# A change to a kernel

A Trainium2 kernel in Tile for eight cores. Each change is traced through the code before it is run; then its result is given, and at the end why.

## The inputs

From the reference program:

~~~python
kernel_name = 'mk_macaron_d1_jaxref_r4_05bff1'
~~~

The reference program's inputs, by name, type and shape, before any split over the cores:

~~~text
L0_attn_x: bfloat16 [2, 2048, 256]
L0_attn_Wp: bfloat16 [256, 40]
L0_attn_bp: bfloat16 [40]
L0_attn_Wv: bfloat16 [256, 256]
L0_attn_Wo: bfloat16 [256, 256]
L0_ffn_attn_nw: bfloat16 [256]
L0_ffn_attn_nb: bfloat16 [256]
L0_ffn_wg: bfloat16 [256, 8]
L0_ffn_inter_w: bfloat16 [8, 256, 1024]
L0_ffn_inter_b: bfloat16 [8, 1024]
L0_ffn_output_w: bfloat16 [8, 1024, 256]
L0_ffn_output_b: bfloat16 [8, 256]
L0_ffn_res_inter_w: bfloat16 [256, 1024]
L0_ffn_res_inter_b: bfloat16 [1024]
L0_ffn_res_output_w: bfloat16 [1024, 256]
L0_ffn_res_output_b: bfloat16 [256]
L0_ffn_res_coef: bfloat16 [256, 2]
~~~

## The kernel

This version passes the check below. Parts that the changes do not touch are left out, as marked.

~~~python
import concourse.bass as bass
import concourse.tile as tile
from concourse import mybir
F32 = mybir.dt.float32
F16 = mybir.dt.float16
BF16 = mybir.dt.bfloat16
I32 = mybir.dt.int32
U32 = mybir.dt.uint32
ALU = mybir.AluOpType
ACT = mybir.ActivationFunctionType
AX = mybir.AxisListType
GROUPS = [list(range(8))]
# ... lines 13 to 21 left out
class Kernel:
    def __init__(self, tc, ins, outs):
        self.tc, self.nc, self.ins, self.out = tc, tc.nc, ins, outs[0]
    def constants(self, cp):
        nc, ins = self.nc, self.ins
# ... lines 27 to 29 left out
        self.wgc = cp.tile([128, 2, 10], BF16, name="wgc_bf")
        self.colb = cp.tile([128, 20], BF16, name="colb")
        def column(lo, n, name, eng):
            src = ins[name][:] if len(ins[name].shape) == 1 else ins[name][0, :]
# ... lines 34 to 41 left out
        def load(name, shape, src, late=False):
            t = cp.tile(shape, BF16, name=name)
            if late:
                late_loads.append((t, src))
            else:
                nc.sync.dma_start(out=t[:], in_=src)
            return t
        def load_late():
            for t, src in late_loads:
                first = t[0:1, 0:1] if len(t.shape) == 2 else t[0:1, 0, 0:1]
                nc.gpsimd.memset(first, 0.0)
                nc.sync.dma_start(out=t[:], in_=src)
        self.load_late = load_late
# ... lines 55 to 61 stand in the diff
        self.rb2 = load("rb2", [1, 256], ins["L0_ffn_res_output_b"].rearrange("(o n) -> o n", o=1), late=True)
        self.wv = load("wv", [128, 2, 256], ins["L0_attn_Wv"].rearrange("(k p) n -> p k n", p=128), late=True)
        self.wp = load("wp", [128, 2, 40], ins["L0_attn_Wp"].rearrange("(k p) n -> p k n", p=128), late=True)
        self.bp = load("bp", [128, 40], ins["L0_attn_bp"][:].partition_broadcast(128), late=True)
        self.wo = load("wo", [128, 2, 256], ins["L0_attn_Wo"].rearrange("(k p) n -> p k n", p=128), late=True)
        ones = cp.tile([128, 128], F32, name="ones")
        nc.gpsimd.memset(ones[:], 1.0)
        def tile(name, shape, dt=F32, fill=None):
            t = cp.tile(shape, dt, name=name)
            if fill is not None:
                nc.gpsimd.memset(t[:], fill)
            return t
        def select(name, dt, op):
            t = tile(name, [128, 128], dt)
            nc.gpsimd.affine_select(out=t[:], in_=ones[:], compare_op=op, fill=0.0, base=0, pattern=[[1, 128]], channel_multiplier=-1)
# ... lines 77 to 82 stand in the diff
        nc.gpsimd.memset(self.epsr[:, 1:2], 1e-17)
        self.onesb = tile("onesb", [1, 128], BF16, fill=1.0)
        ones256 = tile("ones256", [128, 128], fill=1.0 / 256.0)
        self.rev8 = tile("rev8", [128, 8])
        ramp(self.rev8[:], -1, 8, base=8)
        self.id16 = select("id16", F16, ALU.is_equal)
        self.id32 = select("id32", F32, ALU.is_equal)
        self.zero = tile("zero", [32, 128], fill=0.0)
# ... lines 91 to 96 left out
        self.cols = tile("cols", [128, 20])
        self.myrev = tile("myrev", [128, 1])
        self.bw = tile("bw", [128, 10])
        self.gh = tile("gh", [128, 2, 10], F16)
        self.gl = tile("gl", [128, 2, 10], F16)
        gw = tile("gw", [128, 2, 10])
        w32 = tile("w32", [128, 2, 10])
        bcol = tile("bcol", [128, 2, 128])
        self.mpre = tile("mpre", [32, 4, 128], F16)
        self.wcol = tile("wcol", [128, 1])
        io32 = tile("io32", [32, 32])
# ... lines 108 to 128 stand in the diff
            self.upperi = select("upperi", F32, ALU.is_ge)
            nc.gpsimd.memset(self.row[32:33, :], 0.0)
            nc.gpsimd.memset(self.row[32:33, 128:129], 1.0)
            ramp(self.row[0:32, 129:130], 0, 1, mult=128)
            ramp(self.nrow[:, 129:130], 0, 1, mult=-128)
            ramp(self.g1[32:33, :], 1, 512)
            ramp(io32[:], 1, 32)
            ramp(jcol[:], 0, 1, mult=1)
            self.ones16 = tile("ones16", [128, 1], F16, fill=1.0)
            self.upper16 = select("upper16", F16, ALU.is_gt)
        self.constants_late = constants_late
        def constants_attention():
            self.causal = select("causal", F16, ALU.is_ge)
            for d in range(5):
                nc.gpsimd.memset(wf[:, :, (1 << d):(2 << d)], sum(2.0 ** -k for k in range(d + 1, 6)) / 5.0)
# ... lines 144 to 149 stand in the diff
            nc.vector.tensor_copy(self.myrev[:], self.rev8[:, bass.ds(pid, 1)])
        self.setup_routing = setup_routing
        def setup_blocks():
            mp4 = tile("mp4", [32, 4])
            nc.vector.tensor_scalar(out=mp4[:], in0=io32[:, bass.ds(pid * 4, 4)], scalar1=jcol[:], scalar2=None, op0=ALU.is_gt)
            nc.vector.tensor_copy(self.mpre[:], mp4[:].unsqueeze(2).to_broadcast([32, 4, 128]))
        self.setup_blocks = setup_blocks
        def setup_wcol(ps):
            pw = ps.tile([128, 128], F16, name="pw", tag="sm")
            nc.tensor.transpose(pw[:], wf[:].rearrange("p a f -> p (a f)"), self.id16[:])
            nc.vector.tensor_copy(self.wcol[:], pw[:, 0:1])
        self.setup_wcol = setup_wcol
    def stat_tiles(self, sp):
        self.st = sp.tile([128, 4, 6], F32, name="st")
        self.mv = sp.tile([128, 4, 2], F32, name="mv")
        self.sq = sp.tile([128, 2, 4], F32, name="sq")
# ... lines 166 to 182 stand in the diff
        self.nc.scalar.activation(out=z16[:, i, :], in_=xt[:, i, :], func=ACT.Identity, scale=self.rs[:, e, i:i + 1], bias=self.nms[:, i:i + 1])
    def send_z(self, cc, n, z16, i):
        zv = self.zall[n][:, :].rearrange("(r i p) c -> i p r c", i=4, p=128)
        return cc.remote_dma_broadcast_einops(zv[i], z16[:, i, :], remote_sem=self.sems[3 * n], repeat="R p c -> S p R c", exact_deps=True)
    def front(self, sp, pp, cc, xt):
        nc = self.nc
        z16 = sp.tile([128, 4, 256], F16, name="z16")
        xp = pp.tile([128, 2, 512], BF16, name="xp", tag="tr", bufs=2)
# ... lines 191 to 209 stand in the diff
                for k in range(2):
                    nc.tensor.matmul(lg[:, i, :], lhsT=xs[:, k, i * 128:(i + 1) * 128], rhs=g[:, k, :], start=t == 0 and k == 0, stop=t == 1 and k == 1)
        return z16, lg
    def ffn(self, sp, pp, cc, n, xt, z16, lg, emit):
# ... lines 214 to 216 left out
        mv, rs, nms, cols = self.mv, self.rs, self.nms, self.cols
# ... lines 218 to 221 left out
        else:
            nc.vector.tensor_tensor(out=lgs[:], in0=lg[:], in1=self.lx[:], op=ALU.add)
            nc.vector.tensor_tensor(out=lgs[:], in0=lgs[:], in1=rs_all, op=ALU.mult)
        nc.vector.tensor_tensor(out=lgs[:], in0=lgs[:], in1=self.bw[:].unsqueeze(1).to_broadcast([128, 4, 10]), op=ALU.add)
# ... lines 226 to 228 left out
        rev = self.rev8[:].unsqueeze(1).to_broadcast([128, 4, 8])
        mx8 = mx[:, :, 0:1].to_broadcast([128, 4, 8])
        nc.vector.tensor_tensor(out=oh[:], in0=lgs[:, :, 0:8], in1=mx8, op=ALU.is_equal)
        nc.vector.tensor_tensor(out=oh[:], in0=oh[:], in1=rev, op=ALU.mult)
# ... lines 233 to 244 stand in the diff
            for k in range(2):
                nc.tensor.transpose(zt[:, k, i * 128:(i + 1) * 128], z16[:, i, k * 128:(k + 1) * 128], self.id16[:])
        at16 = sp.tile([128, 2, 512], F16, name="at16")
        def affine(dst, src, k, eng):
            if eng is nc.scalar:
# ... lines 250 to 265 stand in the diff
        nc.tensor.transpose(vt[:], vflat, self.id32[:])
        mt = sp.tile([32, 128], F32, name="mt")
        nc.vector.tensor_scalar(out=mt[:], in0=vt[:], scalar1=self.myrev[0:32, :], scalar2=None, op0=ALU.is_equal)
        cum = sp.tile([32, 128], F32, name="cum")
        nc.vector.tensor_tensor_scan(out=cum[:], data0=mt[:], data1=self.zero[:], initial=0.0, op0=ALU.add, op1=ALU.add)
        res1(1)
# ... lines 272 to 277 stand in the diff
        nc.vector.tensor_scalar(out=g1[0:32, :], in0=self.io16[:], scalar1=pb[:, 0:1], scalar2=None, op0=ALU.is_ge)
        nc.vector.tensor_scalar(out=row[0:32, 128:129], in0=pb[:, 0:1], scalar1=-1.0, scalar2=None, op0=ALU.mult)
# ... lines 280 to 282 left out
        tok = sp.tile([128, 4], U32, name="tok")
        junk = sp.tile([128, 128], F16, name="junk")
# ... lines 285 to 291 stand in the diff
                nc.tensor.matmul(sel[:, u, 0:130], lhsT=g1[0:33, c * 128:(c + 1) * 128], rhs=row[0:33, :], start=True, stop=False)
                nc.tensor.matmul(sel[:, u, 0:130], lhsT=g3[:, c * 128:(c + 1) * 128], rhs=nrow[:], start=False, stop=True)
        for h, sel in enumerate(sels):
            for u in range(2):
                c = 2 * h + u
                nc.vector.tensor_scalar(out=junk[:], in0=sel[:, u, 0:128], scalar1=sel[:, u, 128:129], scalar2=None,
                                        op0=ALU.is_le, op1=ALU.add, accum_out=ct[:, c:c + 1])
                nc.vector.tensor_tensor(out=tok[:, c:c + 1], in0=sel[:, u, 129:130], in1=ct[:, c:c + 1], op=ALU.add)
        cc.wait_inc(s_z, self.inc_z, acquire=[zall[:, :]])
# ... lines 301 to 310 stand in the diff
        oho = sp.tile([128, 4, 8], F16, name="oho")
# ... lines 312 to 317 stand in the diff
        def load_half(h):
            xt_ = pp.tile([128, 2, 256], F16, name="xet", tag="tr", bufs=2)
            for u in range(2):
                for k in range(2):
                    nc.tensor.transpose(xt_[:, k, u * 128:(u + 1) * 128], xe[:, 2 * h + u, k * 128:(k + 1) * 128], self.id16[:])
# ... lines 323 to 335 stand in the diff
            nc.tensor.matmul(po[:, c % 2, :], lhsT=he[:, k, c * 128:(c + 1) * 128], rhs=self.ew2[:, k, :], start=k == 0, stop=k == 7)
        def send_y(po, c):
# ... lines 338 to 357 stand in the diff
        nc.vector.tensor_reduce(out=loc[:], in_=lsel[:], axis=AX.X, op=ALU.add)
        sl = sp.tile([128, 4], F32, name="sl")
        nc.vector.tensor_scalar(out=sl[:], in0=vme[:], scalar1=-512.0, scalar2=4096.0, op0=ALU.mult, op1=ALU.add)
        slot = sp.tile([128, 4], U32, name="slot")
        nc.vector.scalar_tensor_tensor(out=slot[:], in0=loc[:], scalar=511.0, in1=sl[:], op0=ALU.min, op1=ALU.add)
        nc.vector.tensor_reduce(out=mx[:, :, 1], in_=lgs[:, :, 8:10], axis=AX.X, op=ALU.max)
        es = sp.tile([128, 4, 10], F32, name="es")
        nc.vector.tensor_tensor(out=es[:, :, 0:8], in0=lgs[:, :, 0:8], in1=mx8, op=ALU.subtract)
        nc.vector.tensor_tensor(out=es[:, :, 8:10], in0=lgs[:, :, 8:10], in1=mx[:, :, 1:2].to_broadcast([128, 4, 2]), op=ALU.subtract)
        po = pp.tile([128, 2, 256], F32, name="po", bufs=2)
        for m in range(8):
            first(1, m)
            if m > 1:
                for t in range(2):
                    step = 2 * (m - 2) + t
# ... lines 373 to 378 left out
        po = pp.tile([128, 2, 256], F32, name="po", bufs=2)
# ... lines 380 to 383 left out
        cc.wait_inc(s_y, inc_y, acquire=[yall[:, :]])
# ... lines 385 to 388 left out
        sm = sp.tile([128, 4, 2], F32, name="sms")
# ... lines 390 to 392 left out
        hc0 = sp.tile([128, 4], F32, name="hc0")
        wm = sp.tile([128, 4], F32, name="wm")
        nc.vector.scalar_tensor_tensor(out=hc0[:], in0=es[:, :, 8], scalar=0.5, in1=sm[:, :, 1], op0=ALU.mult, op1=ALU.mult)
        nc.vector.scalar_tensor_tensor(out=wm[:], in0=es[:, :, 9], scalar=0.5, in1=sm[:, :, 1], op0=ALU.mult, op1=ALU.mult)
        nc.vector.tensor_tensor(out=wm[:], in0=wm[:], in1=sm[:, :, 0], op=ALU.mult)
        nc.vector.scalar_tensor_tensor(out=wm[:], in0=loc[:], scalar=512.0, in1=wm[:], op0=ALU.is_lt, op1=ALU.mult)
        bsc = sp.tile([128, 4, 2], F32, name="bsc")
        nc.vector.tensor_scalar(out=bsc[:, :, 0], in0=rs[:, 0, :], scalar1=0.5, scalar2=1.0, op0=ALU.mult, op1=ALU.add)
        nc.vector.scalar_tensor_tensor(out=bsc[:, :, 1], in0=mv[:, :, 0], scalar=-0.5, in1=rs[:, 0, :], op0=ALU.mult, op1=ALU.mult)
# ... lines 402 to 418 stand in the diff
        nc, snd = self.nc, self.snd
        self.normed(self.h16, xt, i, 0)
        ht = pp.tile([128, 2, 128], F16, name="ht", tag="tr", bufs=2)
        for k in range(2):
# ... lines 423 to 429 stand in the diff
            nc.tensor.matmul(pv[:, 0:256], lhsT=hts[:, k, :], rhs=self.wv[:, k, :], start=k == 0, stop=k == 1)
        return pv
    def lead_end(self, sp, pv, i):
        nc, snd = self.nc, self.snd
        lin = sp.tile([128, 40], F32, name="lin", bufs=2)
        nc.vector.tensor_tensor(out=lin[:], in0=pv[:, 256:296], in1=self.bp[:], op=ALU.add)
        src = pv[:, 0:256].rearrange("p (h d) -> p h d", h=8)
        if i % 2 == 0:
            nc.scalar.activation(out=snd[:, :, i, 0:32], in_=src, func=ACT.Copy)
        else:
            nc.vector.tensor_copy(snd[:, :, i, 0:32], src)
        nc.scalar.activation(out=snd[:, :, i, 33:38], in_=lin[:].rearrange("p (h d) -> p h d", h=8), func=ACT.Tanh, scale=0.5)
    def exchange_heads(self, cc):
        snd = self.snd
        s = self.sems[6]
        inc = cc.remote_dma_broadcast_einops(self.rcv[:].rearrange("p (r i) f -> p r (i f)", r=8), snd[:].rearrange("p s i f -> p s (i f)"),
                                             remote_sem=s, rearrange="R P S F -> S P R F")
        cc.wait_inc(s, inc, acquire=[self.rcv[:]])
# ... lines 448 to 472 stand in the diff
        state, psum = {}, {}
        avs = pp.tile([128, 2, 4, 64], F32, name="av")
        def score(n):
            nb, c = chunks[n]
            b, Q = self.order[nb]
# ... lines 478 to 486 stand in the diff
                mm(s[:, 1, 0:384], q0 + 1, 128)
                mm(s[:, 1, 384:512], q0 + 3, 384)
            elif c == "b":
# ... lines 490 to 508 left out
        def values(n):
# ... lines 510 to 523 left out
            for x, (i, lhs, jj) in enumerate(todo):
                nc.tensor.matmul(av[:, i, 0:33], lhsT=lhs, rhs=rcv[:, 16 * b + jj, 0:33], start=first and x == 0,
                                 stop=final and x == len(todo) - 1, skip_group_check=True)
            if final:
                q0 = 16 * b + 4 * Q
                rc = ppool.tile([128, 4, 1], F32, name="rc")
# ... lines 530 to 544 stand in the diff
                    for m, (x, g) in enumerate(terms):
                        for k in range(2):
# ... lines 547 to 553 stand in the diff
                        nc.tensor.transpose(t[:, k, j * 128:(j + 1) * 128], self.wo[:, j, k * 128:(k + 1) * 128], self.idb[:])
                self.wot = sp.tile([128, 2, 256], BF16, name="wot")
                nc.vector.tensor_copy(self.wot[:], t[:])
            else:
                t = pp.tile([128, 2, 10], F32, name="tp")
                for j in range(2):
                    for m, g in enumerate((self.gh, self.gl)):
                        for k in range(2):
                            nc.tensor.matmul(t[:, j, :], lhsT=self.wot[:, k, j * 128:(j + 1) * 128], rhs=g[:, k, :],
# ... lines 563 to 598 stand in the diff
        s = self.sems[7]
        inc = cc.remote_dma_broadcast_einops(self.cr[:].rearrange("p r i d -> p r (i d)"), self.cs[:].rearrange("p (s i) d -> p s (i d)", s=8),
                                             remote_sem=s, rearrange="R P S F -> S P R F")
# ... lines 602 to 634 stand in the diff
        eng = mybir.EngineType
        order = dict(engines={eng.PE, eng.Activation, eng.DVE, eng.Pool})
        self.order = [(0, 3), (0, 0), (0, 2), (0, 1), (1, 0), (1, 3), (1, 1), (1, 2)]
        with tc.sbuf_pool(name="cp", bufs=1) as cp, tc.sbuf_pool(name="sp", bufs=1) as sp:
            self.zall = [nc.dram_tensor("zall%d" % n, [4096, 256], F16) for n in range(2)]
            self.yall = [nc.dram_tensor("yall%d" % n, [4096, 256], F16) for n in range(2)]
            self.vall = [cp.tile([128, 8, 4], F32, name="vall%d" % n) for n in range(2)]
            self.snd = cp.tile([128, 8, 4, 38], F16, name="snd")
            self.rcv = cp.tile([128, 32, 38], F16, name="rcv")
# ... lines 644 to 651 stand in the diff
            self.xs2 = {}
            every = cp.tile([128, 8, 4, 256], BF16, name="every")
            x1 = cp.tile([128, 4, 256], F32, name="x1")
            x2 = cp.tile([128, 4, 256], F32, name="x2")
            self.h16 = cp.tile([128, 4, 256], F16, name="h16")
            self.l16 = cp.tile([128, 4, 256], F16, name="l16")
            fin = cp.tile([128, 4, 256], BF16, name="fin")
            shared = [a[:, :] for a in self.zall + self.yall] + [v[:] for v in self.vall]
            shared += [self.rcv[:], self.cr[:], every[:]]
            with tc.collective(replica_groups=GROUPS, shared_outs=shared, sems=12) as cc:
# ... lines 662 to 667 stand in the diff
                    z16, lg = self.front(sp, pp, cc, self.xbf)
                    pvs = {}
# ... lines 670 to 695 stand in the diff
                        nc.vector.scalar_tensor_tensor(out=fin[:, i, :], in0=me[:, i, :], scalar=wm[:, i:i + 1], in1=base[:, i, :],
                                                       op0=ALU.mult, op1=ALU.add)
                        s = self.sems[8 + i]
                        inc = cc.remote_dma_broadcast_einops(every[:, :, i, :], fin[:, i, :], remote_sem=s, repeat="R p c -> S p R c")
                        cc.wait_inc(s, inc, acquire=[every[:, :, i, :]])
                        (nc.sync if i % 2 == 0 else nc.scalar).dma_start(out=o[:, i, :, :], in_=every[:, :, i, :])
                    self.ffn(sp, pp, cc, 1, x2, z16, lg, emit1)
def kernel(tc, ins, outs):
    Kernel(tc, ins, outs).run()
~~~

## The check

Each version is built for the chip and then run in the instruction-level simulator with its race detector on. The run must end, and the outputs must be finite and agree with the reference within bounds. A version can fail by a data race, a semaphore race, a deadlock, NaN or inf, wrong values, a read of memory that it has not written, or a refusal by the build. The simulator fills memory that was never written with NaN and refuses most reads of bytes that still belong to an earlier tile. Tile gives a tile its slot at its first write; tiles of one tag take their slots in the order in which the code first writes them, while other ready work may be reordered; a deadlock over slots is found when the kernel is built.

## Change 1, to the kernel above

~~~diff
--- before.py
+++ after.py
@@ -55,7 +55,7 @@
         column(12, 8, "L0_ffn_res_inter_b", nc.sync)
         self.rw1 = load("rw1", [128, 2, 1024], ins["L0_ffn_res_inter_w"].rearrange("(k p) n -> p k n", p=128))
         column(4, 8, "L0_ffn_inter_b", nc.sync)
-        self.ew1 = load("ew1", [128, 2, 1024], ins["L0_ffn_inter_w"].rearrange("o (k p) n -> p (o k) n", p=128))
+        self.ew1 = load("ew1", [128, 2, 1024], ins["L0_ffn_inter_w"].rearrange("o (k p) n -> p (o k) n", p=128), late=True)
         self.ew2 = load("ew2", [128, 8, 256], ins["L0_ffn_output_w"].rearrange("o (k p) n -> p (o k) n", p=128), late=True)
         self.eb2 = load("eb2", [128, 256], ins["L0_ffn_output_b"][0, :].partition_broadcast(128), late=True)
         self.rw2 = load("rw2", [128, 8, 256], ins["L0_ffn_res_output_w"].rearrange("(k p) n -> p k n", p=128), late=True)
@@ -77,6 +77,8 @@
             return t
         def ramp(ap, step, n, base=0, mult=0):
             nc.gpsimd.iota(ap, pattern=[[step, n]], base=base, channel_multiplier=mult, allow_small_or_imprecise_dtypes=True)
+        self.fill = cp.tile([128, 512], BF16, name="fill")
+        nc.vector.memset(self.fill[:], 0.5)
         self.idb = select("idb", BF16, ALU.is_equal)
         self.half = tile("half", [128, 4], fill=-0.5)
         self.epsr = tile("epsr", [128, 2], fill=1e-5)
@@ -108,21 +110,33 @@
         jcol = tile("jcol", [32, 1])
         wf = tile("wf", [128, 4, 32], F16)
         def setup_gate(ps):
-            nc.vector.tensor_copy(self.cols[:, 0:4], self.colb[:, 0:4])
-            nc.vector.tensor_copy(w32[:], self.wgc[:])
-            for k in range(2):
+            def scaled(k):
                 nc.vector.tensor_scalar(out=gw[:, k, :], in0=w32[:, k, :], scalar1=self.cols[:, k:k + 1], scalar2=None, op0=ALU.mult)
+            def shifts(k):
                 nc.vector.tensor_copy(bcol[:, k, :], self.cols[:, 2 + k:3 + k].to_broadcast([128, 128]))
-            pm = ps.tile([128, 10], F32, name="pm", tag="sm")
-            for k in range(2):
-                nc.tensor.matmul(pm[:], lhsT=ones256[:], rhs=gw[:, k, :], start=k == 0, stop=k == 1)
-            pmb = ps.tile([128, 10], F32, name="pmb", tag="po", bufs=2)
-            for k in range(2):
-                nc.tensor.matmul(pmb[:], lhsT=bcol[:, k, :], rhs=w32[:, k, :], start=k == 0, stop=k == 1)
-            nc.vector.tensor_tensor(out=gw[:], in0=gw[:], in1=pm[:].unsqueeze(1).to_broadcast([128, 2, 10]), op=ALU.subtract)
-            nc.vector.tensor_copy(self.gh[:], gw[:])
-            nc.vector.tensor_tensor(out=self.gl[:], in0=gw[:], in1=self.gh[:], op=ALU.subtract)
-            nc.vector.tensor_copy(self.bw[:], pmb[:])
+            def step0():
+                nc.vector.tensor_copy(self.cols[:, 0:4], self.colb[:, 0:4])
+                nc.vector.tensor_copy(w32[:], self.wgc[:])
+            def step1():
+                scaled(0)
+                scaled(1)
+                self.pm = ps.tile([128, 10], F32, name="pm", tag="sm")
+                for k in range(2):
+                    nc.tensor.matmul(self.pm[:], lhsT=ones256[:], rhs=gw[:, k, :], start=k == 0, stop=k == 1)
+            def step2():
+                shifts(0)
+                shifts(1)
+                self.pmb = ps.tile([128, 10], F32, name="pmb", tag="po", bufs=2)
+                for k in range(2):
+                    nc.tensor.matmul(self.pmb[:], lhsT=bcol[:, k, :], rhs=w32[:, k, :], start=k == 0, stop=k == 1)
+                self.spin(2)
+            def step3():
+                nc.vector.tensor_tensor(out=gw[:], in0=gw[:], in1=self.pm[:].unsqueeze(1).to_broadcast([128, 2, 10]), op=ALU.subtract)
+                nc.vector.tensor_copy(self.gh[:], gw[:])
+                nc.vector.tensor_tensor(out=self.gl[:], in0=gw[:], in1=self.gh[:], op=ALU.subtract)
+            def step4():
+                nc.vector.tensor_copy(self.bw[:], self.pmb[:])
+            return step0, step1, step2, step3, step4
         self.setup_gate = setup_gate
         def constants_late():
             self.upper = select("upper", F32, ALU.is_gt)
@@ -144,6 +158,8 @@
             nc.gpsimd.memset(wf[:, :, 0:1], 0.0)
             nc.gpsimd.memset(self.snd[:, :, :, 32:33], 1.0)
             nc.gpsimd.memset(self.kf[:, :, 0:1], 1.0)
+            nc.gpsimd.memset(self.kt[:], 0.0)
+            nc.gpsimd.memset(self.qt[:], 0.0)
         self.constants_attention = constants_attention
         def setup_routing():
             nc.vector.tensor_copy(self.cols[:, 4:20], self.colb[:, 4:20])
@@ -166,17 +182,21 @@
         self.rs = sp.tile([128, 2, 4], F32, name="rs")
         self.nms = sp.tile([128, 4], F32, name="nms")
         self.dum = sp.tile([128, 2], F32, name="dum")
-    def stat(self, xt, i):
-        nc = self.nc
-        nc.vector.bn_stats(out=self.st[:, i, :], in_=xt[:, i, :])
-        nc.vector.bn_aggr(out=self.mv[:, i, :], in_=self.st[:, i, :])
-    def rstd(self, lo, hi, e):
+    def bn(self, xt, i):
+        self.nc.vector.bn_stats(out=self.st[:, i, :], in_=xt[:, i, :])
+    def ag(self, i):
+        self.nc.vector.bn_aggr(out=self.mv[:, i, :], in_=self.st[:, i, :])
+    def eps(self, lo, hi, e):
         nc = self.nc
         nc.vector.tensor_scalar(out=self.sq[:, e, lo:hi], in0=self.mv[:, lo:hi, 1], scalar1=self.epsr[:, e:e + 1], scalar2=None, op0=ALU.add)
-        nc.gpsimd.tensor_tensor(out=self.rs[:, e, lo:hi], in0=self.sq[:, e, lo:hi], in1=self.half[:, lo:hi], op=ALU.pow)
+    def pow(self, lo, hi, e):
+        self.nc.gpsimd.tensor_tensor(out=self.rs[:, e, lo:hi], in0=self.sq[:, e, lo:hi], in1=self.half[:, lo:hi], op=ALU.pow)
     def neg_mean(self, lo, hi, e):
         self.nc.vector.scalar_tensor_tensor(out=self.nms[:, lo:hi], in0=self.mv[:, lo:hi, 0], scalar=-1.0, in1=self.rs[:, e, lo:hi],
                                             op0=ALU.mult, op1=ALU.mult)
+    def spin(self, n, cols=512):
+        for _ in range(n):
+            self.nc.tensor.matmul(self.spun[:, 0:cols], lhsT=self.fill[:, 0:128], rhs=self.fill[:, 0:cols], start=True, stop=True)
     def load_table(self, func):
         self.nc.scalar.activation(out=self.dum[:, 1:2], in_=self.dum[:, 0:1], func=func)
     def normed(self, z16, xt, i, e):
@@ -191,19 +211,26 @@
         for i in range(4):
             for k in range(2):
                 nc.tensor.transpose(xp[:, k, i * 128:(i + 1) * 128], xt[:, i, k * 128:(k + 1) * 128], self.idb[:])
+        self.spin(7)
         xs = sp.tile([128, 2, 512], BF16, name="xs")
-        for i in range(4):
-            self.stat(xt, i)
-            self.rstd(i, i + 1, 1)
-            if i > 0:
-                self.neg_mean(i - 1, i, 1)
-        self.neg_mean(3, 4, 1)
+        gate = self.setup_gate(pp)
+        bn, ag, eps, nm = self.bn, self.ag, lambda i: self.eps(i, i + 1, 1), lambda i: self.neg_mean(i, i + 1, 1)
+        pw = lambda i: self.pow(i, i + 1, 1)
+        for f in (lambda: bn(xt, 0), lambda: ag(0), lambda: bn(xt, 1), lambda: eps(0), lambda: ag(1), lambda: bn(xt, 2), lambda: eps(1),
+                  gate[0], lambda: ag(2), gate[1], lambda: eps(2), lambda: nm(0), lambda: bn(xt, 3), gate[2], lambda: ag(3), lambda: nm(1),
+                  lambda: eps(3), lambda: nm(2), gate[3], lambda: nm(3), gate[4]):
+            f()
         for i in range(4):
             self.normed(z16, xt, i, 1)
             if i == 1:
                 nc.scalar.activation(out=xs[:], in_=xp[:], func=ACT.Copy)
-        self.inc_z = sum(self.send_z(cc, 0, z16, i) for i in range(3))
-        self.setup_gate(pp)
+        pw(0)
+        pw(1)
+        pw(2)
+        self.inc_z = self.send_z(cc, 0, z16, 0)
+        pw(3)
+        self.inc_z += self.send_z(cc, 0, z16, 1)
+        self.constants_late()
         lg = pp.tile([128, 4, 10], F32, name="lg", tag="sm")
         for i in range(4):
             for t, g in enumerate((self.gh, self.gl)):
@@ -233,12 +260,10 @@
         vme = sp.tile([128, 4], F32, name="vme")
         nc.vector.tensor_reduce(out=vme[:], in_=oh[:], axis=AX.X, op=ALU.max)
         inc_v = cc.remote_dma_broadcast_einops(vall[:], vme[:], remote_sem=s_v, repeat="R p f -> S p R f")
-        for i in range(3, 4):
+        for i in (2, 3):
             self.inc_z += self.send_z(cc, n, z16, i)
-        self.rstd(0, 4, 0)
         if n == 0:
             self.load_late()
-            self.constants_late()
         cc.wait_inc(s_v, inc_v, acquire=[vall[:]])
         zt = pp.tile([128, 2, 512], F16, name="zt", tag="tr", bufs=2)
         for i in range(4):
@@ -250,16 +275,24 @@
                 nc.scalar.activation(out=dst, in_=src, func=ACT.Identity, scale=cols[:, k:k + 1], bias=cols[:, 2 + k:3 + k])
             else:
                 nc.vector.tensor_scalar(out=dst, in0=src, scalar1=cols[:, k:k + 1], scalar2=cols[:, 2 + k:3 + k], op0=ALU.mult, op1=ALU.add)
+        self.spin(2)
         affine(at16[:, 0, :], zt[:, 0, :], 0, nc.scalar)
         affine(at16[:, 1, :], zt[:, 1, :], 1, nc.vector)
         if n == 0:
             self.setup_routing()
         hr = sp.tile([128, 8, 512], F16, name="hid")
         def res1(m):
-            ph = pp.tile([128, 512], F32, name="ph", bufs=3)
+            ph = pp.tile([128, 512], F32, name="ph", bufs=2)
             for k in range(2):
                 nc.tensor.matmul(ph[:], lhsT=self.rw1[:, k, m * 128:(m + 1) * 128], rhs=at16[:, k, :], start=k == 0, stop=k == 1)
             nc.scalar.activation(out=hr[:, m, :], in_=ph[:], func=ACT.Gelu_apprx_tanh, bias=cols[:, 12 + m:13 + m])
+        pos = [pp.tile([128, 2, 256], F32, name="po", bufs=2) for _ in range(2)]
+        def res2(k):
+            for i in range(4):
+                o = pos[i // 2][:, i % 2, :]
+                if k == 0:
+                    nc.tensor.matmul(o, lhsT=self.onesb[:], rhs=self.rb2[:], start=i % 2 == 0, stop=False, skip_group_check=True)
+                nc.tensor.matmul(o, lhsT=hr[:, k, i * 128:(i + 1) * 128], rhs=self.rw2[:, k, :], start=False, stop=k == 7, skip_group_check=True)
         res1(0)
         vflat = vall[:].rearrange("p r i -> p (r i)")
         vt = pp.tile([32, 128], F32, name="vt", tag="sm")
@@ -272,6 +305,7 @@
         pb = pp.tile([32, 2], F32, name="pb", tag="sm")
         nc.tensor.matmul(pb[:, 0:1], lhsT=self.upper[0:32, 0:32], rhs=cum[:, 127:128], start=True, stop=True)
         nc.tensor.matmul(pb[:, 1:2], lhsT=self.upperi[0:32, 0:32], rhs=cum[:, 127:128], start=True, stop=True)
+        res1(2)
         row, nrow, g1, g3 = self.row, self.nrow, self.g1, self.g3
         nc.gpsimd.tensor_scalar(out=nrow[:, 0:128], in0=cum[:], scalar1=-1.0, scalar2=0.0, op0=ALU.mult, op1=ALU.add)
         nc.vector.tensor_copy(row[0:32, 0:128], cum[:])
@@ -285,7 +319,7 @@
         xe = sp.tile([128, 4, 256], F16, name="xe")
         sels = []
         for h in range(2):
-            sel = pp.tile([128, 2, 256], F32, name="sel", tag="po", bufs=2)
+            sel = pp.tile([128, 2, 256], F32, name="sel", tag="tr", bufs=2)
             sels.append(sel)
             for u in range(2):
                 c = 2 * h + u
@@ -301,10 +335,6 @@
         for c in range(4):
             nc.gpsimd.indirect_dma_start(out=xe[:, c, :], out_offset=None, in_=zall[:, :],
                                          in_offset=bass.IndirectOffsetOnAxis(ap=tok[:, c:c + 1], axis=0))
-        if n == 0:
-            self.constants_attention()
-        for m in range(2, 8):
-            res1(m)
         oha = sp.tile([128, 8, 32], F16, name="oha")
         nc.vector.tensor_tensor(out=oha[:], in0=vflat.unsqueeze(1).to_broadcast([128, 8, 32]),
                                 in1=self.rev8[:].unsqueeze(2).to_broadcast([128, 8, 32]), op=ALU.is_equal)
@@ -312,6 +342,24 @@
         nc.vector.tensor_tensor(out=oho[:], in0=vme[:].unsqueeze(2).to_broadcast([128, 4, 8]), in1=rev, op=ALU.is_equal)
         if n == 0:
             self.setup_blocks()
+        self.eps(0, 4, 0)
+        self.pow(0, 4, 0)
+        if n == 0:
+            self.constants_attention()
+        for m in range(3, 8):
+            res1(m)
+            res2(m - 3)
+        res2(5)
+        pc = pp.tile([32, 8], F32, name="pc", tag="sm")
+        for e in range(8):
+            nc.tensor.matmul(pc[:, e:e + 1], lhsT=oha[:, e, :], rhs=self.ones16[:], start=True, stop=True)
+        res2(6)
+        res2(7)
+        cnt = sp.tile([32, 8], F16, name="cnt")
+        nc.vector.tensor_copy(cnt[:], pc[:])
+        rsv = sp.tile([128, 4, 256], F32, name="rsv")
+        nc.vector.tensor_copy(rsv[:, 0:2, :], pos[0][:])
+        nc.vector.tensor_copy(rsv[:, 2:4, :], pos[1][:])
         ae = sp.tile([128, 2, 512], F16, name="ae")
         he = sp.tile([128, 8, 512], F16, name="hide")
         ye = sp.tile([128, 4, 256], F16, name="ye")
@@ -323,13 +371,15 @@
             sl_ = slice(h * 256, (h + 1) * 256)
             for k in range(2):
                 affine(ae[:, k, sl_], xt_[:, k, :], k, nc.vector)
+        slots = {}
         def first(h, m):
-            ph = pp.tile([128, 512], F32, name="ph", bufs=3)
+            if m % 2 == 0:
+                slots[0] = pp.tile([128, 2, 256], F32, name="pf", tag="ph", bufs=2)
+            ph = slots[0][:, m % 2, :]
             for k in range(2):
-                nc.tensor.matmul(ph[:, 0:256], lhsT=self.ew1[:, k, m * 128:(m + 1) * 128], rhs=ae[:, k, h * 256:(h + 1) * 256],
+                nc.tensor.matmul(ph, lhsT=self.ew1[:, k, m * 128:(m + 1) * 128], rhs=ae[:, k, h * 256:(h + 1) * 256],
                                  start=k == 0, stop=k == 1)
-            nc.scalar.activation(out=he[:, m, h * 256:(h + 1) * 256], in_=ph[:, 0:256], func=ACT.Gelu_apprx_tanh,
-                                 bias=cols[:, 4 + m:5 + m])
+            nc.scalar.activation(out=he[:, m, h * 256:(h + 1) * 256], in_=ph, func=ACT.Gelu_apprx_tanh, bias=cols[:, 4 + m:5 + m])
         yv = yall[:, :].rearrange("(r i p) c -> i p r c", i=4, p=128)
         inc_y = 0
         def second(po, c, k):
@@ -338,20 +388,15 @@
             nc.vector.tensor_tensor(out=ye[:, c, :], in0=po[:, c % 2, :], in1=self.eb2[:], op=ALU.add)
             return cc.remote_dma_broadcast_einops(yv[c], ye[:, c, :], remote_sem=s_y, repeat="R p c -> S p R c", exact_deps=True)
         load_half(0)
+        pl = pp.tile([128, 4, 8], F32, name="pl", tag="sm")
+        for i in range(4):
+            nc.tensor.matmul(pl[:, i, :], lhsT=self.upper16[:], rhs=oho[:, i, :], start=True, stop=False)
+            nc.tensor.matmul(pl[:, i, :], lhsT=self.mpre[:, i, :], rhs=cnt[:], start=False, stop=True)
         for m in range(3):
             first(0, m)
         load_half(1)
         for m in range(3, 8):
             first(0, m)
-        pc = pp.tile([32, 8], F32, name="pc", tag="sm")
-        for e in range(8):
-            nc.tensor.matmul(pc[:, e:e + 1], lhsT=oha[:, e, :], rhs=self.ones16[:], start=True, stop=True)
-        cnt = sp.tile([32, 8], F16, name="cnt")
-        nc.vector.tensor_copy(cnt[:], pc[:])
-        pl = pp.tile([128, 4, 8], F32, name="pl", tag="sm")
-        for i in range(4):
-            nc.tensor.matmul(pl[:, i, :], lhsT=self.upper16[:], rhs=oho[:, i, :], start=True, stop=False)
-            nc.tensor.matmul(pl[:, i, :], lhsT=self.mpre[:, i, :], rhs=cnt[:], start=False, stop=True)
         lsel = sp.tile([128, 4, 8], F32, name="lsel")
         nc.vector.tensor_tensor(out=lsel[:], in0=pl[:], in1=oho[:], op=ALU.mult)
         loc = sp.tile([128, 4], F32, name="loc")
@@ -402,17 +447,10 @@
         base = sp.tile([128, 4, 256], F32, name="base")
         for i in range(4):
             nc.scalar.activation(out=base[:, i, :], in_=xt[:, i, :], func=ACT.Identity, scale=bsc[:, i, 0:1], bias=bsc[:, i, 1:2])
+            nc.vector.scalar_tensor_tensor(out=base[:, i, :], in0=rsv[:, i, :], scalar=hc0[:, i:i + 1], in1=base[:, i, :],
+                                           op0=ALU.mult, op1=ALU.add)
         if n == 0:
             self.setup_wcol(pp)
-        for h in range(2):
-            po = pp.tile([128, 2, 256], F32, name="po", bufs=2)
-            for u in range(2):
-                i = 2 * h + u
-                nc.tensor.matmul(po[:, u, :], lhsT=self.onesb[:], rhs=self.rb2[:], start=True, stop=False)
-                for k in range(8):
-                    nc.tensor.matmul(po[:, u, :], lhsT=hr[:, k, i * 128:(i + 1) * 128], rhs=self.rw2[:, k, :], start=False, stop=k == 7)
-                nc.vector.scalar_tensor_tensor(out=base[:, i, :], in0=po[:, u, :], scalar=hc0[:, i:i + 1], in1=base[:, i, :],
-                                               op0=ALU.mult, op1=ALU.add)
         for i in range(4):
             emit(i, me, wm, base)
     def lead(self, sp, pp, xt, i):
@@ -423,7 +461,7 @@
             nc.tensor.transpose(ht[:, k, :], self.h16[:, i, k * 128:(k + 1) * 128], self.id16[:])
         hts = sp.tile([128, 2, 128], F16, name="hts", bufs=2)
         nc.scalar.activation(out=hts[:], in_=ht[:], func=ACT.Copy)
-        pv = pp.tile([128, 512], F32, name="pv", tag="ph", bufs=3)
+        pv = pp.tile([128, 512], F32, name="pv", tag="ph", bufs=2)
         for k in range(2):
             nc.tensor.matmul(pv[:, 256:296], lhsT=hts[:, k, :], rhs=self.wp[:, k, :], start=k == 0, stop=k == 1)
         for k in range(2):
@@ -448,25 +486,19 @@
     def attend(self, sp, pp, ppool):
         nc, kf, kt, qt, rcv, cs = self.nc, self.kf, self.kt, self.qt, self.rcv, self.cs
         offs = [0, 512, 1024, 896]
-        def features(b):
+        def features(eng, b):
             t = slice(16 * b, 16 * b + 16)
             for d in range(5):
                 w = 1 << d
-                nc.vector.tensor_tensor(out=kf[:, t, w:2 * w], in0=kf[:, t, 0:w],
+                eng.tensor_tensor(out=kf[:, t, w:2 * w], in0=kf[:, t, 0:w],
                                         in1=rcv[:, t, 33 + d:34 + d].to_broadcast([128, 16, w]), op=ALU.mult)
-        def flip(g, pk, slot):
-            j = 2 * g
-            nc.tensor.transpose(pk[0:64, slot, :], kf[:, j:j + 2, :].rearrange("p a f -> p (a f)"), self.id16[:])
-        def keys(g, n, pk, slot):
-            nc.vector.tensor_scalar(out=kt[:, g:g + n, :], in0=pk[0:64, slot:slot + n, :], scalar1=self.wcol[0:64, :], scalar2=None, op0=ALU.mult)
-        def queries(g, n, pk, slot, engines):
-            q2 = qt[:].rearrange("f (g u) t -> f g u t", u=2)
-            for (dst, src), eng in zip((((0, 0), 0), ((32, 1), 32), ((32, 0), 0), ((0, 1), 32)), engines):
-                o, i = q2[dst[0]:dst[0] + 32, g:g + n, dst[1], :], pk[src:src + 32, slot:slot + n, :]
-                if eng is nc.scalar:
-                    nc.scalar.activation(out=o, in_=i, func=ACT.Copy)
-                else:
-                    nc.vector.tensor_copy(o, i)
+        def flip(t0, n, pk):
+            for x in range(n):
+                nc.tensor.transpose(pk[0:32, x, :], kf[:, t0 + x, :], self.id16[:])
+        def take(t0, n, pk, x=0):
+            nc.vector.tensor_copy(qt[0:32, t0:t0 + n, :], pk[0:32, x:x + n, :])
+        def keys(t0, n, eng):
+            eng.tensor_scalar(out=kt[0:32, t0:t0 + n, :], in0=qt[0:32, t0:t0 + n, :], scalar1=self.wcol[0:32, :], scalar2=0.0, op0=ALU.mult, op1=ALU.add)
         chunks = []
         for nb, (b, Q) in enumerate(self.order):
             chunks += [(nb, "a"), (nb, "b")] + [(nb, c) for c in range(0, 4 * Q, 2)]
@@ -478,9 +510,7 @@
             q0 = 16 * b + 4 * Q
             qall = qt[:, q0:q0 + 4, :].rearrange("f j t -> f (j t)")
             def mm(dst, j, lo):
-                g = j % 2
-                nc.tensor.matmul(dst, lhsT=kt[32 * g:32 * g + 32, j // 2, :], rhs=qall[32 * g:32 * g + 32, lo:512],
-                                 start=True, stop=True)
+                nc.tensor.matmul(dst, lhsT=kt[:, j, :], rhs=qall[:, lo:512], start=True, stop=True)
             s = psum[n] = pp.tile([128, 2, 512], F32, name="s", bufs=3)
             if c == "a":
                 mm(s[:, 0, :], q0, 0)
@@ -530,15 +560,18 @@
                 nc.vector.reciprocal(rc[:], av[:, :, 32:33])
                 nc.vector.tensor_tensor(out=cs[:, q0:q0 + 4, :], in0=av[:, :, 0:32], in1=rc[:].to_broadcast([128, 4, 32]), op=ALU.mult)
         def x_logits(step):
-            if step < 2:
-                part = (self.h16, self.l16)[step]
-                t = pp.tile([128, 2, 512], F16, name="tp")
-                for i in range(4):
+            if step < 4:
+                part = (self.h16, self.l16)[step // 2]
+                t = pp.tile([128, 2, 256], F16, name="tp")
+                for u in range(2):
+                    i = 2 * (step % 2) + u
                     for k in range(2):
-                        nc.tensor.transpose(t[:, k, i * 128:(i + 1) * 128], part[:, i, k * 128:(k + 1) * 128], self.id16[:])
-                self.xs2[step] = sp.tile([128, 2, 512], F16, name="xs2%d" % step)
-                nc.vector.tensor_copy(self.xs2[step][:], t[:])
-            elif step == 2:
+                        nc.tensor.transpose(t[:, k, u * 128:(u + 1) * 128], part[:, i, k * 128:(k + 1) * 128], self.id16[:])
+                if step % 2 == 0:
+                    self.xs2[step // 2] = sp.tile([128, 2, 512], F16, name="xs2%d" % (step // 2))
+                lo = 256 * (step % 2)
+                nc.vector.tensor_copy(self.xs2[step // 2][:, :, lo:lo + 256], t[:])
+            elif step == 4:
                 t = pp.tile([128, 4, 10], F32, name="tp")
                 terms = [(self.xs2[0], self.gh), (self.xs2[0], self.gl), (self.xs2[1], self.gh)]
                 for i in range(4):
@@ -547,7 +580,7 @@
                             nc.tensor.matmul(t[:, i, :], lhsT=x[:, k, i * 128:(i + 1) * 128], rhs=g[:, k, :],
                                              start=m == 0 and k == 0, stop=m == 2 and k == 1)
                 nc.vector.tensor_copy(self.lx[:], t[:])
-            elif step == 3:
+            elif step == 5:
                 t = pp.tile([128, 2, 256], BF16, name="tp")
                 for j in range(2):
                     for k in range(2):
@@ -563,36 +596,43 @@
                                              start=m == 0 and k == 0, stop=m == 1 and k == 1)
                 nc.vector.tensor_copy(self.wgh[:], t[:])
                 nc.vector.tensor_tensor(out=self.wgl[:], in0=t[:], in1=self.wgh[:], op=ALU.subtract)
-        features(0)
-        pk0 = pp.tile([128, 8, 128], F16, name="tp")
-        for x, g in enumerate((6, 7, 0, 1, 2, 3, 4, 5)):
-            flip(g, pk0, x)
-        queries(6, 2, pk0, 0, [nc.scalar, nc.scalar, nc.vector, nc.vector])
-        keys(6, 2, pk0, 0)
+        features(nc.vector, 0)
+        pka = pp.tile([128, 4, 512], F16, name="pka", tag="s", bufs=3)
+        pkb = pp.tile([128, 16, 128], F16, name="pkb", tag="s", bufs=3)
+        a4 = pka[:, 0, :].rearrange("p (x t) -> p x t", x=4)
+        flip(12, 4, a4)
+        flip(0, 8, pkb)
+        take(12, 4, a4)
+        keys(12, 4, nc.vector)
         score(0)
+        take(0, 4, pkb)
+        keys(0, 4, nc.vector)
+        pk = pp.tile([128, 8, 128], F16, name="tp")
+        flip(8, 4, pk)
         score(1)
-        keys(0, 6, pk0, 2)
-        queries(0, 6, pk0, 2, [nc.vector] * 4)
-        features(1)
+        steps = {0: lambda: (take(4, 4, pkb, 4), keys(4, 4, nc.vector)), 1: lambda: (take(8, 4, pk), keys(8, 4, nc.vector))}
+        features(nc.gpsimd, 1)
+        tiles = {}
+        def later(x):
+            tiles[x] = pp.tile([128, 8, 128], F16, name="tp")
+            flip(16 + 4 * x, 4, tiles[x])
+            take(16 + 4 * x, 4, tiles[x])
+            keys(16 + 4 * x, 4, nc.gpsimd)
+        for x in range(4):
+            steps[3 + 2 * x] = lambda x=x: later(x)
+        for x in range(7):
+            steps[11 + x] = lambda x=x: x_logits(x)
         N = len(chunks)
-        pk1 = None
         for n in range(N):
             exponent(n)
+            if n in (0, 1):
+                steps[n]()
             if n + 2 < N:
                 score(n + 2)
             if n > 0:
                 values(n - 1)
-            if n == 3:
-                pk1 = pp.tile([128, 8, 128], F16, name="tp")
-            if 3 <= n < 7:
-                flip(8 + 2 * (n - 3), pk1, 2 * (n - 3))
-                flip(9 + 2 * (n - 3), pk1, 2 * (n - 3) + 1)
-            if n == 7:
-                keys(8, 8, pk1, 0)
-            if n == 8:
-                queries(8, 8, pk1, 0, [nc.vector] * 4)
-            if n in (11, 13, 15, 17, 19):
-                x_logits((n - 11) // 2)
+            if n > 1 and n in steps:
+                steps[n]()
         values(N - 1)
     def merge(self, sp, pp, cc, xt, xo):
         nc = self.nc
@@ -602,33 +642,56 @@
         cc.wait_inc(s, inc, acquire=[self.cr[:]])
         z16 = sp.tile([128, 4, 256], F16, name="z16")
         lg = pp.tile([128, 4, 10], F32, name="lg", tag="sm")
-        pos = []
-        for i in range(4):
-            ct_ = sp.tile([128, 2, 4, 32], F16, name="ct_", bufs=2)
+        ctss = []
+        self.spin(6)
+        def turn(i):
+            ct_ = sp.tile([128, 2, 4, 32], F16, name="ct_", bufs=4)
             nc.vector.tensor_copy(ct_[:], self.cr[:, :, i, :].rearrange("p (k r) d -> p k r d", k=2))
             pt = pp.tile([128, 2, 128], F16, name="pt", tag="tr", bufs=2)
             for k in range(2):
                 nc.tensor.transpose(pt[:, k, :], ct_[:, k, :, :].rearrange("p r d -> p (r d)"), self.id16[:])
             cts = sp.tile([128, 2, 128], F16, name="cts", bufs=4)
             nc.scalar.activation(out=cts[:], in_=pt[:], func=ACT.Copy)
-            pos.append((cts, pt))
-        for i in range(4):
-            cts = pos[i][0]
-            po = pp.tile([128, 256], F32, name="pq", tag="ph", bufs=3)
+            ctss.append(cts)
+        def project(i):
+            cts = ctss[i]
+            po = pp.tile([128, 256], F32, name="pq", tag="po", bufs=2)
             for k in range(2):
                 nc.tensor.matmul(po[:], lhsT=cts[:, k, :], rhs=self.wo[:, k, :], start=k == 0, stop=k == 1)
+            nc.vector.tensor_tensor(out=xo[:, i, :], in0=po[:], in1=xt[:, i, :], op=ALU.add)
+        bn, ag, eps, nm = self.bn, self.ag, lambda i: self.eps(i, i + 1, 1), lambda i: self.neg_mean(i, i + 1, 1)
+        pw = lambda i: self.pow(i, i + 1, 1)
+        turn(0)
+        turn(1)
+        project(0)
+        turn(2)
+        bn(xo, 0)
+        project(1)
+        turn(3)
+        ag(0)
+        bn(xo, 1)
+        eps(0)
+        project(2)
+        project(3)
+        ag(1)
+        bn(xo, 2)
+        eps(1)
+        nm_order = (lambda: ag(2), lambda: bn(xo, 3), lambda: eps(2), lambda: ag(3), lambda: nm(0), lambda: eps(3), lambda: nm(1), lambda: nm(2), lambda: nm(3))
+        for f in nm_order:
+            f()
+        for i in range(4):
             for t, g in enumerate((self.wgh, self.wgl)):
                 for k in range(2):
-                    nc.tensor.matmul(lg[:, i, :], lhsT=cts[:, k, :], rhs=g[:, k, :], start=t == 0 and k == 0, stop=t == 1 and k == 1)
-            nc.vector.tensor_tensor(out=xo[:, i, :], in0=po[:], in1=xt[:, i, :], op=ALU.add)
-            self.stat(xo, i)
-            self.rstd(i, i + 1, 1)
-            if i > 0:
-                self.neg_mean(i - 1, i, 1)
-                self.normed(z16, xo, i - 1, 1)
-        self.neg_mean(3, 4, 1)
-        self.normed(z16, xo, 3, 1)
-        self.inc_z = sum(self.send_z(cc, 1, z16, i) for i in range(3))
+                    nc.tensor.matmul(lg[:, i, :], lhsT=ctss[i][:, k, :], rhs=g[:, k, :], start=t == 0 and k == 0, stop=t == 1 and k == 1)
+        self.spin(3)
+        for i in range(4):
+            self.normed(z16, xo, i, 1)
+        pw(0)
+        pw(1)
+        self.inc_z = self.send_z(cc, 1, z16, 0)
+        pw(2)
+        pw(3)
+        self.inc_z += self.send_z(cc, 1, z16, 1)
         return z16, lg
     def run(self):
         nc, tc = self.nc, self.tc
@@ -644,8 +707,8 @@
             self.cs = cp.tile([128, 32, 32], F16, name="cs")
             self.cr = cp.tile([128, 8, 4, 32], F16, name="cr")
             self.kf = cp.tile([128, 32, 32], F16, name="kf")
-            self.kt = cp.tile([64, 16, 128], F16, name="kt")
-            self.qt = cp.tile([64, 32, 128], F16, name="qt")
+            self.kt = cp.tile([128, 32, 128], F16, name="kt")
+            self.qt = cp.tile([128, 32, 128], F16, name="qt")
             self.lx = cp.tile([128, 4, 10], F32, name="lx")
             self.wgh = cp.tile([128, 2, 10], F16, name="wgh")
             self.wgl = cp.tile([128, 2, 10], F16, name="wgl")
@@ -662,6 +725,7 @@
                 self.sems = cc.sems
                 with tc.psum_pool(name="psf0", bufs=1, reuse_waits="tile") as pp, tc.manual_schedule(**order):
                     self.stat_tiles(sp)
+                    self.spun = pp.tile([128, 512], F32, name="spun")
                     self.constants(cp)
                     nc.vector.memset(self.dum[:], 0.0)
                     self.load_table(ACT.Gelu_apprx_tanh)
@@ -670,26 +734,39 @@
                     def emit0(i, me, wm, base):
                         nc.vector.scalar_tensor_tensor(out=x1[:, i, :], in0=me[:, i, :], scalar=wm[:, i:i + 1], in1=base[:, i, :],
                                                        op0=ALU.mult, op1=ALU.add)
-                        self.stat(x1, i)
-                        self.rstd(i, i + 1, 0)
                         if i > 0:
-                            self.neg_mean(i - 1, i, 0)
-                            pvs[i - 1] = self.lead(sp, pp, x1, i - 1)
-                        if i > 1:
-                            self.lead_end(sp, pvs[i - 2], i - 2)
+                            tail(i)
                         if i == 3:
-                            self.neg_mean(3, 4, 0)
-                            pvs[3] = self.lead(sp, pp, x1, 3)
-                            self.lead_end(sp, pvs[2], 2)
-                            self.lead_end(sp, pvs[3], 3)
+                            tail(4)
+                            tail(5)
+                            tail(6)
+                            tail(7)
+                    def tail(x):
+                        for d, f in ((1, stage1), (2, stage2), (3, stage3), (4, stage4)):
+                            if 0 <= x - d < 4:
+                                f(x - d)
+                    def stage1(i):
+                        self.bn(x1, i)
+                        self.ag(i)
+                        self.eps(i, i + 1, 0)
+                        self.pow(i, i + 1, 0)
+                    def stage2(i):
+                        self.neg_mean(i, i + 1, 0)
+                        pvs[i] = self.lead(sp, pp, x1, i)
+                    def stage3(i):
+                        self.lead_end(sp, pvs[i], i)
+                    def stage4(i):
+                        pass
                     self.ffn(sp, pp, cc, 0, self.xbf, z16, lg, emit0)
                     self.exchange_heads(cc)
+                    self.spin(8)
                     nc.gpsimd.tensor_copy(self.h16[:], x1[:])
                     nc.gpsimd.tensor_tensor(out=self.l16[:], in0=x1[:], in1=self.h16[:], op=ALU.subtract)
                 with tc.psum_pool(name="psa", bufs=1, reuse_waits="tile") as pp, tc.sbuf_pool(name="pp", bufs=2) as ppool, tc.manual_schedule(**order):
                     self.attend(sp, pp, ppool)
                     self.load_table(ACT.Gelu_apprx_tanh)
                 with tc.psum_pool(name="psf1", bufs=1, reuse_waits="tile") as pp, tc.manual_schedule(**order):
+                    self.spun = pp.tile([128, 512], F32, name="spun")
                     z16, lg = self.merge(sp, pp, cc, x1, x2)
                     o = self.out.rearrange("b t d -> (b t) d").rearrange("(r i p) d -> p i r d", r=8, p=128)
                     def emit1(i, me, wm, base):
~~~

### Trace

1. The hunks in order.
   - `ew1` becomes a late load.
   - New bf16 SBUF tile `fill`, memset on the vector engine.
   - `setup_gate` is split into `step0`..`step4`, with PSUM tiles `pm` (tag "sm") and `pmb` (tag "po").
   - Memsets of `kt` and `qt` are added.
   - `stat` and `rstd` are split into `bn`, `ag`, `eps`, `pow`; `spin` is new and writes PSUM tile `spun`.
   - `front` runs a fixed list, then `normed`, then `pw(0)`..`pw(3)` with two sends.
   - `ffn`: sends i=2,3 move in; `res2` uses two "po" tiles; `sel` goes to tag "tr"; "ph" drops to 2 buffers; `rsv` holds the residual result.
   - `first` packs two halves into one "ph" tile; the `pc`/`pl` work moves earlier.
   - `attend`: one 32-row block per key tile, padded to 128 partitions; `pka`/`pkb` on tag "s"; features and keys of batch 1 on GpSimd.
   - `merge`: `turn`/`project`, then the statistics list, `normed`, `pw`.
   - `run`: `spun` tiles, staged `tail`.

2. `ew1` late: `load_late` does a memset on the first element, then the load, both before `first(0, 0)` reads `self.ew1`. The write precedes the read in the code, so this closes.

3. `fill` is [128,512] bf16, written by `nc.vector.memset(self.fill[:], 0.5)` in `constants`. `spun` is created before `self.constants(cp)` and first written in `front`. The spin matmul reads `fill[:, 0:128]` and `fill[:, 0:cols]` and writes 512 fp32 columns of `spun`, which is one 2 KiB bank. Every one has `start=True`, and no other tile is meant to share its bank.

4. PSUM banks in `psf0`: spun 1, "sm" 1, "tr" 2, "po" 2, "ph" 2, together 8 of 8. `merge`/`psf1` uses the same tags, again 8. In `psa`: `av` is 2·4·64·4 = 2048 B, 1 bank; "s" is 4096 B, 2 banks, times 3 is 6; "tp" 1. Total 8. `pka` is 4·512·2 = 4096 B and `pkb` 16·128·2 = 4096 B, matching the "s" slot. Space holds.

5. Gate steps: `step0` writes `cols[:, 0:4]` and `w32`; `step1` reads them into `gw` and starts `pm`; `step2` fills `bcol` and `pmb`; `step3` reads `pm`; `step4` reads `pmb`. The list calls gate[0], [1], [2], [3], [4] in that order. `pm` in "sm" is read before `lg` takes that slot. The order closes.

6. Who writes `self.rs[:, 1, i]` before `neg_mean` reads it? `eps` writes only `sq`. The sole writer of `rs` is `pow`: `self.nc.gpsimd.tensor_tensor(out=self.rs[:, e, lo:hi], ...)`. `neg_mean` has `in1=self.rs[:, e, lo:hi]`. The old `stat`/`rstd` loop emitted `rstd(i)`, with the pow inside, before `neg_mean(i)`.

7. The new list in `front`, run by hand: bn0, ag0, bn1, eps0, ag1, bn2, eps1, gate0, ag2, gate1, eps2, nm0, bn3, gate2, ag3, nm1, eps3, nm2, gate3, nm3, gate4. There is no `pw` in it. `pw` is only defined as a lambda above. Then `for i in range(4): self.normed(z16, xt, i, 1)` reads `scale=self.rs[:, e, i:i + 1]` and `bias=self.nms[...]`. Only after that come `pw(0)`, `pw(1)`, `pw(2)`, the send of z 0, and `pw(3)`.

8. Could the order across engines save this? `pow` runs on GpSimd, `neg_mean` on VectorE, `normed` on ScalarE. Dependencies are taken from the access history in the order of the code: a read that is traced before a write gives a write-after-read edge, so `pw(0)` waits for `nm0` and `normed(0)`. Nothing makes `nm0` wait for `pw(0)`. `manual_schedule` fixes queue orders for the four engines; nothing printed turns a later write into the source of an earlier read.

9. Is there an earlier writer of `rs`? `stat_tiles(sp)` creates the tile with no fill. `run` memsets only `dum`. `constants` fills `half`, `epsr` and others; its elided lines do not show `rs`, and none of the printed setup does. `front` is the first user, and in it the first access to `rs` is the read in `nm0`, at column [1, 0]. That memory is unwritten, hence NaN where the simulator lets it be read.

10. `merge` repeats the pattern: `nm_order` has nm(0)..nm(3), then four `normed`, then `pw(0)`. There `rs[:, 1, :]` would hold the values that `front`'s late `pw` left, so the scale would be that of the first norm. This is met only later.

11. `pow` elsewhere: `self.eps(0, 4, 0)`, then `self.pow(0, 4, 0)` in `ffn`, before `bsc` reads `rs[:, 0, :]`. `stage1` also calls eps, then pow, before `stage2`'s `neg_mean`. Both close, which leaves the row e=1 alone at fault.

12. `res2` accumulation: for k=0, i=0 has `start=True`, which clears the bank's bits; i=1 has `start=False` in the other 256 columns. The Trainium skill's page on PSUM says a matmul without the first flag overwrites where the bit is clear, so i=1 seeds correctly; k=1..7 add. i=2,3 use the second bank. `first` puts m even and odd in one bank with `start=True` each; the odd one clears bits only after the even half is complete, and clearing leaves data intact.

13. Slots of "s" in `attend`: pka, pkb, then `score(0)` take three; `score(1)` gets pka's after `take(12, 4, a4)`; `score(2)` gets `score(0)`'s after the Exp of `exponent(0)`; pkb's is free after step 0's `take(4, 4, pkb, 4)`. No cycle. The zero rows 32..127 of `kt`, `qt` come from the memsets in `constants_attention`, so the 128-deep product adds zeros. GpSimd operands there are SBUF only.

14. Ranking: the read of `rs` in `nm0` precedes every write of that tile in the code, holds on any schedule that follows the traced dependencies, and comes in the first phase of the kernel. The stale scale in `merge` is second. The forecast is a read of memory never written; a NaN report, or a build failure because the tile has no slot at that read, are the less likely forms of the same fault.

Verdict before the run: it reads memory that it has not written, or goes out of bounds (chance of passing: 6 in 100).

### Result

The version read memory that it had not written, or went out of bounds.

~~~text
concourse.bass_interp.WorkerFailure: Worker process crashed during simulation: 2 (exit code 1), 3 (exit code 1), 5 (exit code 1), 6 (exit code 1), 7 (exit code 1), 8 (exit code 1)
Worker 2 raised RuntimeError: Attempt to read data for sbuf tensor rs_129 (id: 27) accessed memory that's uninitialized
(The other workers' errors are in this exception's `raised`, and on stderr.)
~~~

## Trying a fix

Steps 7 and 9 found this: the message's `rs_129` on worker 2 is the tile `self.rs`, read in `front` before any `pw`. Each `pw(i)` belongs between `eps(i)` and `nm(i)`. `merge`, step 10, has the same slip and is mended too.

~~~diff
--- before.py
+++ after.py
@@ -217,7 +217,8 @@
         bn, ag, eps, nm = self.bn, self.ag, lambda i: self.eps(i, i + 1, 1), lambda i: self.neg_mean(i, i + 1, 1)
         pw = lambda i: self.pow(i, i + 1, 1)
-        for f in (lambda: bn(xt, 0), lambda: ag(0), lambda: bn(xt, 1), lambda: eps(0), lambda: ag(1), lambda: bn(xt, 2), lambda: eps(1),
-                  gate[0], lambda: ag(2), gate[1], lambda: eps(2), lambda: nm(0), lambda: bn(xt, 3), gate[2], lambda: ag(3), lambda: nm(1),
-                  lambda: eps(3), lambda: nm(2), gate[3], lambda: nm(3), gate[4]):
+        for f in (lambda: bn(xt, 0), lambda: ag(0), lambda: bn(xt, 1), lambda: eps(0), lambda: pw(0), lambda: ag(1), lambda: bn(xt, 2),
+                  lambda: eps(1), lambda: pw(1), gate[0], lambda: ag(2), gate[1], lambda: eps(2), lambda: pw(2), lambda: nm(0),
+                  lambda: bn(xt, 3), gate[2], lambda: ag(3), lambda: nm(1),
+                  lambda: eps(3), lambda: pw(3), lambda: nm(2), gate[3], lambda: nm(3), gate[4]):
             f()
         for i in range(4):
@@ -225,9 +226,5 @@
             if i == 1:
                 nc.scalar.activation(out=xs[:], in_=xp[:], func=ACT.Copy)
-        pw(0)
-        pw(1)
-        pw(2)
         self.inc_z = self.send_z(cc, 0, z16, 0)
-        pw(3)
         self.inc_z += self.send_z(cc, 0, z16, 1)
         self.constants_late()
@@ -672,4 +669,5 @@
         bn(xo, 1)
         eps(0)
+        pw(0)
         project(2)
         project(3)
@@ -677,5 +675,7 @@
         bn(xo, 2)
         eps(1)
-        nm_order = (lambda: ag(2), lambda: bn(xo, 3), lambda: eps(2), lambda: ag(3), lambda: nm(0), lambda: eps(3), lambda: nm(1), lambda: nm(2), lambda: nm(3))
+        pw(1)
+        nm_order = (lambda: ag(2), lambda: bn(xo, 3), lambda: eps(2), lambda: pw(2), lambda: ag(3), lambda: nm(0), lambda: eps(3), lambda: pw(3),
+                    lambda: nm(1), lambda: nm(2), lambda: nm(3))
         for f in nm_order:
             f()
@@ -687,9 +687,5 @@
         for i in range(4):
             self.normed(z16, xo, i, 1)
-        pw(0)
-        pw(1)
         self.inc_z = self.send_z(cc, 1, z16, 0)
-        pw(2)
-        pw(3)
         self.inc_z += self.send_z(cc, 1, z16, 1)
         return z16, lg
~~~

In both norms every `pw(i)` now follows `eps(i)` and precedes `nm(i)` and `normed`, so each read of `rs[:, 1, i]` has its writer. No tile, bank or semaphore count changes. The moved GpSimd work waits only for vector work traced before it, so no new cycle arises. What is left is a second fault hidden in the later rewrites of `ffn` or `attend`, whose slots and accumulation recount cleanly. Chance of passing: 88 in 100.

The patched version passed the check.

The pass confirms that `pow` before `neg_mean` cures the fault; `merge` was not tested alone, and nothing was run on a chip. The patch gives up an interleaving: in the code the send of z 0 now stands behind `pw(3)` in both functions. The forecast's "waits only for vector work traced before it" is false: in `merge`, each `pw` also waits for ScalarE's earlier `normed` read of the same `rs` column.

## Why change 1 failed

Tile takes dependencies from the accesses in code order, so a later `pow` is made to wait for the reads, and no read waits for it. That rule, with the printed order of the calls, decides the case. Before the change `rstd(i, i + 1, 1)` contained the pow and stood before the `neg_mean` call for the same column. A chip would be harmed as well: the scale and mean terms would come from leftover SBUF bytes (not run).

The trace in hindsight. Steps 6 to 9 decided it and hold. The bank sums of step 4 recount to 8 in `psf0` and 8 in `psa`.

False in a detail: step 1, "sends i=2,3 move in". The send of i=3 already stood in `ffn` as `for i in range(3, 4)`, and only that of i=2 moved there; this does not touch the finding. Step 7 does not mention the second send, of z 1, after `pw(3)`, but the order it gives is true.

Step 9 rested partly on left-out lines of `constants`; the message settles that none had written the bytes read. Step 10's second fault, `merge` reading `front`'s stale values, stands in the printed code, but no run showed it by itself; the patched version puts each `pw` before its `nm` there too.

To carry over. When a helper that computed and stored a value is split and its pieces are rescheduled by hand, check for each reader that the piece writing its operand stands earlier in the code, since Tile orders a later write after the read.
